# A change to a kernel

A Trainium2 kernel in Tile for eight cores. Each change is traced through the code before it is run; then its result is given, and at the end why.

## The inputs

From the reference program:

~~~python
kernel_name = 'mk_prb_d1_jaxref_r8_6bbae1'
~~~

The reference program's inputs, by name, type and shape, before any split over the cores:

~~~text
L0_attn_x: bfloat16 [32, 256, 128]
L0_attn_Wq: bfloat16 [128, 128]
L0_attn_Wk: bfloat16 [128, 128]
L0_attn_Wv: bfloat16 [128, 128]
L0_attn_Wo: bfloat16 [128, 128]
L0_ffn_ln1_w: bfloat16 [128]
L0_ffn_ln1_b: bfloat16 [128]
L0_ffn_in_proj_w: bfloat16 [384, 128]
L0_ffn_in_proj_b: bfloat16 [384]
L0_ffn_out_proj_w: bfloat16 [128, 128]
L0_ffn_out_proj_b: bfloat16 [128]
L0_ffn_ln2_w: bfloat16 [128]
L0_ffn_ln2_b: bfloat16 [128]
L0_ffn_router_w: bfloat16 [8, 128]
L0_ffn_w1: bfloat16 [8, 128, 256]
L0_ffn_w2: bfloat16 [8, 256, 128]
~~~

## The kernel

This version passes the check below. Parts that the changes do not touch are left out, as marked.

~~~python
import ml_dtypes
import numpy as np
import concourse.bass as bass
import concourse.tile as tile
from concourse import mybir
BF = mybir.dt.bfloat16
F32 = mybir.dt.float32
I32 = mybir.dt.int32
ALU = mybir.AluOpType
ACTF = mybir.ActivationFunctionType
AX = mybir.AxisListType
EPS = 1e-5
SH_A = 40.0
SH_B = 32.0
NEG = -30000.0
LIM = 1e32
def input_shard_spec():
    return {}
def _const_table():
    row = np.arange(128)
    ident = np.eye(128, dtype=np.float32)
# ... lines 22 to 24 left out
    maskb = np.where(s[None, :] >= t[:, None], 0.0, NEG).astype(np.float32)
# ... lines 26 to 29 left out
def kernel(tc: tile.TileContext, ins: dict, outs: list) -> None:
# ... lines 31 to 34 left out
    a_loc = nc.dram_tensor("a_loc", [4, 256, 128], BF, kind="Internal")
# ... lines 36 to 40 left out
    ):
        def psm(shape, dt, name):
            return pp.tile(shape, dt, name=name, tag="m", bufs=3)
        def pss(shape, dt, name):
            return pp.tile(shape, dt, name=name, tag="s", bufs=2)
        def psa(shape, dt, name):
            return pp.tile(shape, dt, name=name, tag="a", bufs=1)
# ... lines 48 to 50 left out
        xb = cp.tile([128, 8, 128], BF, name="xb")
# ... lines 52 to 62 left out
        ident = cbf[:, 0:128]
# ... lines 64 to 66 left out
        maskb = cbf[:, 268:780]
# ... lines 68 to 70 left out
        w1 = cp.tile([128, 8, 256], BF, name="w1")
        w2 = cp.tile([128, 16, 128], BF, name="w2")
# ... lines 73 to 91 left out
        tok = cp.tile([128, 4, 2, 48, 32], BF, name="tok")
# ... lines 93 to 98 left out
        vb = cp.tile([128, 8, 16, 9], BF, name="vb")
# ... lines 100 to 119 left out
        ra = cp.tile([128, 24], F32, name="ra")
# ... lines 121 to 135 left out
        whi = cp.tile([128, 384], BF, name="whi")
        wlo = cp.tile([128, 256], BF, name="wlo")
# ... lines 138 to 140 left out
        nc.vector.tensor_tensor(out=wlo[:], in0=wccf, in1=whi[:, 0:256], op=ALU.subtract)
        xta = cp.tile([128, 8, 128], BF, name="xta")
        def a_xt(lo, n):
            tp = psm([128, n, 128], BF, "tpa")
            for i in range(n):
                nc.tensor.transpose(tp[:, i, :], xa[:, (lo + i) // 2, (lo + i) % 2, :], ident)
            nc.scalar.copy(out=xta[:, lo:lo + n, :], in_=tp[:])
# ... lines 148 to 199 stand in the diff
            rk = wp.tile([128, 16], F32, name="rk")
            nc.vector.tensor_scalar(out=rk[:], in0=kvs[:], scalar1=1e-30, scalar2=None, op0=ALU.max)
            nc.vector.reciprocal(out=rk[:], in_=rk[:])
            u = wp.tile([128, 2, 16], F32, name="u")
            w = wp.tile([128, 2, 16], BF, name="w")
            nc.vector.scalar_tensor_tensor(out=u[:], in0=s7[:, :, 16:32], scalar=256.0 / 28.0,
                                           in1=rk[:].unsqueeze(1).to_broadcast([128, 2, 16]), op0=ALU.mult, op1=ALU.mult)
# ... lines 207 to 236 left out
        def a_kt(src, mu, fast=False):
            kt = wp.tile([128, 4, 256], BF, name="kt")
            ktp = psm([128, 4, 256], BF, "ktp")
            for g in range(4):
                for c in range(2):
                    nc.tensor.transpose(ktp[:, g, c * 128:(c + 1) * 128],
                                        src[:, c, 16 + 4 * g:20 + 4 * g, :].rearrange("p h d -> p (h d)"), ident)
            for g in range(4):
                nc.vector.tensor_scalar(out=kt[:, g, :], in0=ktp[:, g, :], scalar1=mu[:, g:g + 1],
                                        scalar2=None, op0=ALU.subtract)
            return kt
        def a_qt(src, eng=None):
            qt = wp.tile([128, 4, 256], BF, name="qt")
            qtp = psm([128, 4, 256], BF, "qtp")
            for g in range(4):
                for c in range(2):
                    nc.tensor.transpose(qtp[:, g, c * 128:(c + 1) * 128],
                                        src[:, c, 4 * g:4 * g + 4, :].rearrange("p h d -> p (h d)"), ident)
            if eng is nc.scalar:
                nc.scalar.copy(out=qt[:], in_=qtp[:])
            else:
                nc.vector.tensor_copy(out=qt[:], in_=qtp[:])
            return qt
        def a_sc(qt, kt, g, hp):
            sp = pss([128, 2, 512], F32, "sp")
            for c in range(2):
                for hh in range(2):
                    r0 = 32 * (2 * hp + hh)
                    nc.tensor.matmul(
                        sp[:, hh, c * 256:(c + 1) * 256],
                        lhsT=kt[r0:r0 + 12, g, c * 128:(c + 1) * 128],
                        rhs=qt[r0:r0 + 12, g, :], start=True, stop=True)
            return sp
        def a_ex(sp, shift):
            pt = wp.tile([128, 2, 512], BF, name="pt", bufs=4)
            nc.scalar.activation(out=pt[:], in_=sp[:], func=ACTF.Exp, scale=0.125, bias=-shift)
            return pt
        def a_av(av, pt, src, g, hp):
            for hh in range(2):
                h = 4 * g + 2 * hp + hh
                for cs in range(2):
                    for c in range(2):
                        nc.tensor.matmul(
                            av[:, cs, h, :],
                            lhsT=pt[:, hh, c * 256 + cs * 128:c * 256 + cs * 128 + 128],
                            rhs=src[:, c, 32 + h, 0:9], start=(c == 0), stop=(c == 1))
        chka = cp.tile([128, 4, 2, 16], F32, name="chka")
        chkb = cp.tile([128, 4, 4, 8], F32, name="chkb")
        def a_norm(av, rc):
            nc.vector.reciprocal(out=rc, in_=av[:, :, :, 8])
# ... lines 287 to 314 stand in the diff
                src = wp.tile([128, 2, 48, 32], BF, name="srcx", bufs=1)
                tokb = tok[:, bass.ds(bi, 1), :, :, :].rearrange("p o c h d -> p (o c) h d")
                nc.vector.tensor_copy(out=src[:, :, 0:32, :], in_=tokb[:, :, 0:32, :])
                nc.vector.tensor_copy(out=src[:, :, 32:48, 0:9], in_=tokb[:, :, 32:48, 0:9])
                mux = wp.tile([128, 4], F32, name="mux", bufs=1)
                nc.vector.tensor_copy(out=mux[:], in_=mus[:, bass.ds(bi, 1), :].rearrange("p o g -> p (o g)"))
                kt = a_kt(src, mux)
                qt = a_qt(src)
                nm = wp.tile([128, 2, 16], F32, name="nm", bufs=1)
                for g in range(4):
                    for hp in range(2):
                        sp = pss([128, 2, 2, 256], F32, "spx")
                        for cs in range(2):
                            for hh in range(2):
                                r0 = 32 * (2 * hp + hh)
                                nc.tensor.matmul(sp[:, hh, cs, :], lhsT=qt[r0:r0 + 12, g, cs * 128:(cs + 1) * 128],
                                                 rhs=kt[r0:r0 + 12, g, :], start=True, stop=True)
                        h0 = 4 * g + 2 * hp
                        nc.vector.tensor_reduce(out=nm[:, :, h0:h0 + 2].rearrange("p c h -> p h c"), in_=sp[:], axis=AX.X, op=ALU.max)
                nmt = wp.tile([128, 2, 16, 32], BF, name="nmt", bufs=1)
                nc.vector.memzero(nmt[:])
                nc.vector.tensor_scalar(out=nmt[:, :, :, 10], in0=nm[:], scalar1=-1.0, scalar2=None, op0=ALU.mult)
                nc.vector.scalar_tensor_tensor(out=nmt[:, :, :, 11], in0=nm[:], scalar=-1.0, in1=nmt[:, :, :, 10],
                                               op0=ALU.mult, op1=ALU.subtract)
                nmp = psm([128, 4, 256], BF, "nmp")
                for g in range(4):
                    for c in range(2):
                        nc.tensor.transpose(nmp[:, g, c * 128:(c + 1) * 128],
                                            nmt[:, c, 4 * g:4 * g + 4, :].rearrange("p h d -> p (h d)"), ident)
                qt2 = wp.tile([128, 4, 256], BF, name="qt2", bufs=1)
                nc.vector.tensor_tensor(out=qt2[:], in0=nmp[:], in1=qt[:], op=ALU.add)
                av = psa([128, 2, 16, 9], F32, "avx")
                for g in range(4):
# ... lines 348 to 354 stand in the diff
                nc.tensor.transpose(tpw[:, i, :], ipw[:, i, :], ident)
            nc.tensor.transpose(tpw[:, 3, :], opw[:], ident)
            nc.tensor.transpose(tpw[:, 4, 0:8], rw[:], ident[0:8, 0:8])
            nc.tensor.transpose(tpw[:, 5, 0:7], vrow[:], ident[0:7, 0:7])
            wts = cp.tile([128, 4, 128], BF, name="wts")
            nc.vector.tensor_copy(out=wts[:], in_=tpw[:, 0:4, :])
            rwt = cp.tile([128, 8], BF, name="rwt")
            nc.vector.tensor_copy(out=rwt[:], in_=tpw[:, 4, 0:8])
            vecf = cp.tile([128, 8], F32, name="vecf")
# ... lines 364 to 366 left out
            m4f = cp.tile([128, 4], F32, name="m4f")
# ... lines 368 to 371 left out
            obias = cp.tile([128, 128], F32, name="obias")
# ... lines 373 to 376 left out
        q4 = cp.tile([128, 4, 1024], BF, name="q4")
        ktb0 = cp.tile([128, 1024], BF, name="ktb0")
        ktb = cp.tile([128, 1024], BF, name="ktb")
        xltf = xlt[:].rearrange("p g t -> p (g t)")
        def b_xt(q, vecf):
            tp = psm([128, 4, 128], BF, "tpb")
            for i in range(4):
                nc.tensor.transpose(tp[:, i, :], xln[:, 4 * q + i, :], ident)
            nc.vector.tensor_scalar(out=xlt[:, 4 * q:4 * q + 4, :], in0=tp[:], scalar1=vecf[:, 0:1], scalar2=vecf[:, 1:2],
                                    op0=ALU.mult, op1=ALU.add)
        def b_qk(q, wts, vecf, m4f):
# ... lines 388 to 395 left out
            nc.vector.tensor_copy(out=ktb0[:, sl], in_=p2[:])
            k3 = ktb0[:, sl].rearrange("p (n s) -> p n s", s=32)
            nc.gpsimd.tensor_tensor(out=ktb[:, sl].rearrange("p (n s) -> p n s", s=32), in0=k3,
                                    in1=k3[:, :, 0:1].to_broadcast([128, 16, 32]), op=ALU.subtract)
        def b_v(q, wts):
            p3 = psm([128, 4, 16, 8], F32, "pv")
            for i in range(4):
                nc.tensor.matmul(p3[:, i, :, :].rearrange("p h d -> p (h d)"), lhsT=xlt[:, 4 * q + i, :], rhs=wts[:, 2, :], start=True, stop=True)
            nc.vector.tensor_copy(out=vb[:, 4 * q:4 * q + 4, :, 0:8], in_=p3[:])
        oln = cp.tile([128, 8, 128], BF, name="oln")
        def b_sc(kq, qq, rp):
            sb_ = pss([128, 2, 4, 128], F32, "sb")
            for r in range(2):
                nc.tensor.matmul(sb_[:, r, :, :].rearrange("p g c -> p (g c)"), lhsT=ident, rhs=maskb, start=True, stop=False,
                                 skip_group_check=True)
            for g in range(4):
                for r in range(2):
                    r0 = 32 * (2 * rp + r)
                    for j in range(4):
                        n0 = (g * 4 + j) * 32
                        nc.tensor.matmul(
                            sb_[32 * j:32 * j + 32, r, g, :].rearrange("p (h s) -> p h s", h=4),
                            lhsT=kq[r0:r0 + 32, n0:n0 + 32], rhs=qq[r0:r0 + 32, :, n0:n0 + 32],
                            start=False, stop=True, tile_position=(r0, 32 * j), skip_group_check=True)
            return sb_
        def b_av(pb, vq, dst, rc, rp):
            ob = psm([128, 4, 8, 9], F32, "ob")
            for g in range(4):
                for h in range(8):
                    for j in range(4):
                        nc.tensor.matmul(ob[32 * j:32 * j + 32, g, h, :], lhsT=pb[32 * j:32 * j + 32, h // 4, g, h % 4, :],
                                         rhs=vq[32 * j:32 * j + 32, g, 8 * rp + h, :], start=True, stop=True,
                                         tile_position=(32 * j, 32 * j))
            nc.vector.reciprocal(out=rc, in_=ob[:, :, :, 8])
            nc.vector.tensor_tensor(out=dst, in0=ob[:, :, :, 0:8], in1=rc.unsqueeze(3).to_broadcast([128, 4, 8, 8]), op=ALU.mult)
        isq8 = float(1.0 / np.sqrt(8.0))
        def b_ex(sb_):
            pb = wp.tile([128, 2, 4, 4, 32], BF, name="pb")
            nc.scalar.activation(out=pb[:].rearrange("p r g h s -> p (r g h s)"),
                                 in_=sb_[:].rearrange("p r g c -> p (r g c)"), func=ACTF.Exp, scale=isq8, bias=-SH_B)
            return pb
        oln4 = oln[:].rearrange("p g (r h d) -> p g r h d", r=2, d=8)
        def b_exact():
            with tc.For_i(0, 2, 1) as gi:
                kq = wp.tile([128, 512], BF, name="kqx", bufs=1)
                qq = wp.tile([128, 4, 512], BF, name="qqx", bufs=1)
                vq = wp.tile([128, 4, 16, 9], BF, name="vqx", bufs=1)
                nc.vector.tensor_copy(out=kq[:], in_=ktb[:, bass.ds(gi * 512, 512)])
                nc.vector.tensor_copy(out=qq[:], in_=q4[:, :, bass.ds(gi * 512, 512)])
                nc.vector.tensor_copy(out=vq[:], in_=vb[:, bass.ds(gi * 4, 4), :, :])
                for rp in range(2):
                    sb_ = b_sc(kq[:], qq[:], rp)
                    pb = wp.tile([128, 2, 4, 4, 32], BF, name="pb")
                    for r in range(2):
                        s1 = wp.tile([128, 512], F32, name="s1", bufs=1)
                        nc.vector.tensor_copy(out=s1[:], in_=sb_[:, r, :, :].rearrange("p g c -> p (g c)"))
                        s2 = wp.tile([128, 16, 32], F32, name="s2", bufs=1)
                        nc.vector.transpose(out=s2[:].rearrange("p h s -> p (h s)"), in_=s1[:])
                        m1 = wp.tile([128, 16], F32, name="m1", bufs=1)
                        nc.vector.tensor_reduce(out=m1[:], in_=s2[:], axis=AX.X, op=ALU.max)
                        nc.vector.tensor_tensor(out=s2[:], in0=s2[:], in1=m1[:].unsqueeze(2).to_broadcast([128, 16, 32]), op=ALU.subtract)
                        p1 = wp.tile([128, 512], BF, name="p1", bufs=1)
                        nc.scalar.activation(out=p1[:], in_=s2[:].rearrange("p h s -> p (h s)"), func=ACTF.Exp, scale=isq8)
                        nc.vector.transpose(out=pb[:, r, :, :, :].rearrange("p g h s -> p (g h s)"), in_=p1[:])
                    rcx = wp.tile([128, 4, 8], F32, name="rcy", bufs=1)
                    b_av(pb, vq[:], oln4[:, bass.ds(gi * 4, 4), rp, :, :], rcx[:], rp)
        x1 = cp.tile([128, 8, 128], F32, name="x1")
        h2t = cp.tile([128, 8, 128], BF, name="h2t")
        ge = cp.tile([128, 8, 8], F32, name="ge")
        stx = cp.tile([128, 8, 6], F32, name="stx")
        mvx = cp.tile([128, 8, 2], F32, name="mvx")
        olt = cp.tile([128, 8, 128], BF, name="olt")
        h2 = cp.tile([128, 8, 128], BF, name="h2")
# ... lines 469 to 479 stand in the diff
            nc.vector.tensor_tensor(out=x1[:, 4 * q:4 * q + 4, :], in0=p[:], in1=xnb[:, 4 * q:4 * q + 4, :], op=ALU.add)
        def m_norm(q):
            s = slice(4 * q, 4 * q + 4)
            for i in range(4 * q, 4 * q + 4):
                nc.vector.bn_stats(out=stx[:, i, :], in_=x1[:, i, :])
                nc.vector.bn_aggr(out=mvx[:, i, :], in_=stx[:, i, :])
            nc.vector.tensor_scalar(out=vx[:, s], in0=mvx[:, s, 1], scalar1=EPS, scalar2=None, op0=ALU.add)
            rsqrt(rx[:, s], vx[:, s], 4, f"rx{q}")
            for i in range(4 * q, 4 * q + 4):
                nc.vector.tensor_scalar(out=h2[:, i, :], in0=x1[:, i, :], scalar1=mvx[:, i, 0:1], scalar2=rx[:, i:i + 1],
                                        op0=ALU.subtract, op1=ALU.mult)
        def m_t(q, vecf):
            tp = psm([128, 4, 128], BF, "tph")
            for i in range(4):
                nc.tensor.transpose(tp[:, i, :], h2[:, 4 * q + i, :], ident)
            nc.vector.tensor_scalar(out=h2t[:, 4 * q:4 * q + 4, :], in0=tp[:], scalar1=vecf[:, 2:3], scalar2=vecf[:, 3:4],
                                    op0=ALU.mult, op1=ALU.add)
# ... lines 497 to 499 left out
        def m_router1(rwt):
            lp = psm([128, 8, 8], F32, "lp")
            for i in range(8):
                nc.tensor.matmul(lp[:, i, :], lhsT=h2t[:, i, :], rhs=rwt[:], start=True, stop=True)
            nc.vector.tensor_copy(out=lg[:], in_=lp[:])
            lm = cp.tile([128, 8], F32, name="lm")
            nc.vector.tensor_reduce(out=lm[:], in_=lg[:], axis=AX.X, op=ALU.max)
            nc.vector.tensor_tensor(out=ls[:], in0=lg[:], in1=bc8(lm[:]), op=ALU.subtract)
            nc.scalar.activation(out=ge[:], in_=ls[:], func=ACTF.Exp)
        def m_router2():
# ... lines 510 to 512 left out
            nc.vector.scalar_tensor_tensor(out=l2[:], in0=eq[:], scalar=-1e30, in1=ls[:], op0=ALU.mult, op1=ALU.add)
            t2 = cp.tile([128, 8], F32, name="t2")
            nc.vector.tensor_reduce(out=t2[:], in_=l2[:], axis=AX.X, op=ALU.max)
            nc.vector.tensor_tensor(out=eq[:], in0=ls[:], in1=bc8(t2[:]), op=ALU.is_ge)
            gs = cp.tile([128, 8], F32, name="gs")
            nc.vector.tensor_reduce(out=gs[:], in_=ge[:], axis=AX.X, op=ALU.add)
# ... lines 519 to 582 stand in the diff
        def sc(i):
            if i < len(steps):
                kind, p, q, r = steps[i]
                if kind == "a":
# ... lines 587 to 649 stand in the diff
            with tc.collective(replica_groups=[list(range(8))], shared_outs=[a_all[:]], sems=1) as cc:
                (recv,) = cc.sems
                inc = cc.remote_dma_broadcast_einops(
                    a_all[:].flatten(), a_loc[:].flatten(), remote_sem=recv, rearrange="R (b S c) -> S (R b c)", sizes={"b": 4})
                cc.wait_inc(recv, inc, acquire=[a_all[:]])
            for j in range(4):
# ... lines 656 to 669 stand in the diff
~~~

## The check

Each version is built for the chip and then run in the instruction-level simulator with its race detector on. The run must end, and the outputs must be finite and agree with the reference within bounds. A version can fail by a data race, a semaphore race, a deadlock, NaN or inf, wrong values, a read of memory that it has not written, or a refusal by the build. The simulator fills memory that was never written with NaN and refuses most reads of bytes that still belong to an earlier tile. Tile gives a tile its slot at its first write; tiles of one tag take their slots in the order in which the code first writes them, while other ready work may be reordered; a deadlock over slots is found when the kernel is built.

## Change 1, to the kernel above

~~~diff
--- before.py
+++ after.py
@@ -148,52 +148,61 @@
         a_xt(0, 2)
         a_xt(2, 4)
         a_xt(6, 2)
-        stb = cp.tile([128, 8, 6], F32, name="stb")
-        mvb = cp.tile([128, 8, 2], F32, name="mvb")
+        sumb = cp.tile([128, 2, 8], F32, name="sumb")
+        mvb = cp.tile([128, 2, 8], F32, name="mvb")
+        msq = cp.tile([128, 8], F32, name="msq")
+        junk = cp.tile([128, 128], F32, name="junk")
         xln = cp.tile([128, 8, 128], BF, name="xln")
         xnb = cp.tile([128, 8, 128], F32, name="xnb")
         nmr = cp.tile([128, 8], F32, name="nmr")
         def b_stats(i):
-            nc.vector.bn_stats(out=stb[:, i, :], in_=xb[:, i, :])
-            nc.vector.bn_aggr(out=mvb[:, i, :], in_=stb[:, i, :])
+            nc.scalar.activation(out=junk[:], in_=xb[:, i, :], func=ACTF.Identity, accum_out=sumb[:, 0, i:i + 1])
+            nc.scalar.activation(out=junk[:], in_=xb[:, i, :], func=ACTF.Square, accum_out=sumb[:, 1, i:i + 1])
         def norms():
-            vv = mvb[:, :, 1]
+            vv = mvb[:, 1, :]
+            nc.vector.tensor_scalar(out=mvb[:, 0, :], in0=sumb[:, 0, :], scalar1=1.0 / 128, scalar2=None, op0=ALU.mult)
+            nc.vector.tensor_tensor(out=msq[:], in0=mvb[:, 0, :], in1=mvb[:, 0, :], op=ALU.mult)
+            nc.vector.scalar_tensor_tensor(out=vv, in0=sumb[:, 1, :], scalar=1.0 / 128, in1=msq[:], op0=ALU.mult, op1=ALU.subtract)
             nc.vector.tensor_scalar(out=va[:, 2:8], in0=mva[:, 2:8, 1], scalar1=EPS, scalar2=None, op0=ALU.add)
             nc.vector.tensor_scalar(out=va[:, 8:16], in0=vv, scalar1=EPS, scalar2=None, op0=ALU.add)
             nc.vector.tensor_scalar(out=va[:, 16:24], in0=vv, scalar1=1.0 + EPS, scalar2=EPS * EPS, op0=ALU.mult, op1=ALU.add)
             rsqrt(ra[:, 2:24], va[:, 2:24], 22, "r1")
-            nc.vector.scalar_tensor_tensor(out=nmr[:], in0=mvb[:, :, 0], scalar=-1.0, in1=ra[:, 16:24], op0=ALU.mult, op1=ALU.mult)
+            nc.vector.scalar_tensor_tensor(out=nmr[:], in0=mvb[:, 0, :], scalar=-1.0, in1=ra[:, 16:24], op0=ALU.mult, op1=ALU.mult)
             for i in range(8):
                 if i % 2:
                     nc.scalar.activation(out=xln[:, i, :], in_=xb[:, i, :], func=ACTF.Identity, scale=ra[:, 16 + i:17 + i], bias=nmr[:, i:i + 1])
                 else:
-                    nc.vector.tensor_scalar(out=xln[:, i, :], in0=xb[:, i, :], scalar1=mvb[:, i, 0:1], scalar2=ra[:, 16 + i:17 + i],
+                    nc.vector.tensor_scalar(out=xln[:, i, :], in0=xb[:, i, :], scalar1=mvb[:, 0, i:i + 1], scalar2=ra[:, 16 + i:17 + i],
                                             op0=ALU.subtract, op1=ALU.mult)
         def b_xnb(obias):
             for i in range(8):
-                nc.gpsimd.tensor_scalar(out=xnb[:, i, :], in0=xb[:, i, :], scalar1=mvb[:, i, 0:1], scalar2=ra[:, 8 + i:9 + i],
+                nc.gpsimd.tensor_scalar(out=xnb[:, i, :], in0=xb[:, i, :], scalar1=mvb[:, 0, i:i + 1], scalar2=ra[:, 8 + i:9 + i],
                                         op0=ALU.subtract, op1=ALU.mult)
             nc.gpsimd.tensor_tensor(out=xnb[:], in0=xnb[:], in1=obias[:].unsqueeze(1).to_broadcast([128, 8, 128]), op=ALU.add)
         c7 = 1.0 / 7
         sq7 = cp.tile([128, 4, 2, 32], F32, name="sq7")
-        def a_qkv(b):
-            sq = wp.tile([128, 2, 256], F32, name="sq")
-            for c in range(2):
-                i = 2 * b + c
-                qp = psm([128, 384], F32, "qp")
-                nc.tensor.matmul(qp[:], lhsT=xta[:, i, :], rhs=whi[:], start=True, stop=False)
-                nc.tensor.matmul(qp[:, 0:256], lhsT=xta[:, i, :], rhs=wlo[:], start=False, stop=True)
-                nc.scalar.activation(out=sq[:, c, :], in_=qp[:, 0:256], func=ACTF.Square, scale=ra[:, i:i + 1])
-                nc.vector.tensor_scalar(
-                    out=tok[:, b, c, :, 0:8], in0=qp[:].rearrange("p (h d) -> p h d", d=8),
-                    scalar1=ra[:, i:i + 1], scalar2=None, op0=ALU.mult,
-                )
+        sqs = {}
+        def a_qkv(b, c):
+            if c == 0:
+                sqs[b] = wp.tile([128, 2, 256], F32, name="sq")
+            sq = sqs[b]
+            i = 2 * b + c
+            qp = psm([128, 384], F32, "qp")
+            nc.tensor.matmul(qp[:], lhsT=xta[:, i, :], rhs=whi[:], start=True, stop=False)
+            nc.tensor.matmul(qp[:, 0:256], lhsT=xta[:, i, :], rhs=wlo[:], start=False, stop=True)
+            nc.scalar.activation(out=sq[:, c, :], in_=qp[:, 0:256], func=ACTF.Square, scale=ra[:, i:i + 1])
+            nc.vector.tensor_scalar(
+                out=tok[:, b, c, :, 0:8], in0=qp[:].rearrange("p (h d) -> p h d", d=8),
+                scalar1=ra[:, i:i + 1], scalar2=None, op0=ALU.mult,
+            )
+        def a_var(b):
+            sq = sqs[b]
             s7 = sq7[:, b, :, :]
             nc.vector.tensor_reduce(out=s7.rearrange("p c h -> p (c h)"), in_=sq[:].rearrange("p c (h d) -> p (c h) d", d=8), axis=AX.X, op=ALU.add)
             nc.vector.tensor_scalar(out=tok[:, b, :, 16:32, 8], in0=s7[:, :, 16:32], scalar1=c7, scalar2=None, op0=ALU.mult)
-            return s7
         mus = cp.tile([128, 4, 4], F32, name="mus")
-        def a_mu1(b, s7, eng):
+        def a_mu1(b, eng):
+            s7 = sq7[:, b, :, :]
             kvs = psm([128, 16], F32, "kvs")
             for c in range(2):
                 nc.tensor.matmul(kvs[:], lhsT=onesb[:], rhs=tok[:, b, c, 16:32, 8], start=(c == 0), stop=(c == 1))
@@ -287,28 +296,32 @@
             ao = wp.tile([128, 2, 16, 8], BF, name="ao")
             nc.vector.tensor_tensor(out=ao[:], in0=av[:, :, :, 0:8], in1=rc.unsqueeze(3).to_broadcast([128, 2, 16, 8]), op=ALU.mult)
             return ao
-        def a_out(ao, dst):
+        def a_tr(ao):
             aop = psm([128, 2, 128], BF, "aop")
             for c in range(2):
                 nc.tensor.transpose(aop[:, c, :], ao[:, c, :, :].rearrange("p h d -> p (h d)"), ident)
             aot = wp.tile([128, 2, 128], BF, name="aot")
             nc.vector.tensor_copy(out=aot[:], in_=aop[:])
+            return aot
+        def a_wo(aot, dst):
             yp = psm([128, 2, 128], F32, "yp")
             for c in range(2):
                 nc.tensor.matmul(yp[:, c, :], lhsT=aot[:, c, :], rhs=wo[:], start=True, stop=True)
             ya = wp.tile([128, 2, 128], BF, name="ya")
             nc.vector.tensor_copy(out=ya[:], in_=yp[:])
             nc.sync.dma_start(out=dst, in_=ya[:])
-        def unsafe_flag(rc, name):
+        def count_safe(rc, name):
             cm = cp.tile([128, 128], F32, name=name + "cm")
-            nc.vector.reciprocal(out=cm[:], in_=rc)
-            nc.vector.tensor_tensor(out=cm[:], in0=cm[:], in1=rc, op=ALU.add)
+            nc.vector.tensor_scalar(out=cm[:], in0=rc, scalar1=1.0 / LIM, scalar2=None, op0=ALU.is_ge)
+            nc.vector.scalar_tensor_tensor(out=cm[:], in0=rc, scalar=LIM, in1=cm[:], op0=ALU.is_le, op1=ALU.mult)
             cs = cp.tile([128, 1], F32, name=name + "cs")
             nc.vector.tensor_reduce(out=cs[:], in_=cm[:], axis=AX.X, op=ALU.add)
+            return cs
+        def read_flag(cs, name):
             cps = psm([1, 1], F32, name + "cps")
             nc.tensor.matmul(cps[:], lhsT=cs[:], rhs=onesf[:], start=True, stop=True)
             fl = cp.tile([1, 1], I32, name=name + "fl")
-            nc.vector.tensor_scalar(out=fl[:], in0=cps[:], scalar1=LIM, scalar2=0.0, op0=ALU.is_le, op1=ALU.is_equal)
+            nc.vector.tensor_scalar(out=fl[:], in0=cps[:], scalar1=128.0 * 128.0, scalar2=None, op0=ALU.not_equal)
             return nc.values_load(fl[0:1, 0:1], min_val=0, max_val=1)
         def a_exact():
             with tc.For_i(0, 4, 1) as bi:
@@ -348,7 +361,7 @@
                     for hp in range(2):
                         a_av(av, a_ex(a_sc(qt2, kt, g, hp), 0.0), src, g, hp)
                 rcx = wp.tile([128, 2, 16], F32, name="rcx", bufs=1)
-                a_out(a_norm(av, rcx[:]), a_loc[bass.ds(bi, 1), :, :].rearrange("o (p c) f -> p (o c) f", c=2))
+                a_wo(a_tr(a_norm(av, rcx[:])), a_loc[bass.ds(bi, 1), :, :].rearrange("o (p c) f -> p (o c) f", c=2))
         def b_weights():
             tpw = psm([128, 6, 128], BF, "tpw")
             for i in range(3):
@@ -469,11 +482,12 @@
         vx = cp.tile([128, 8], F32, name="vx")
         rx = cp.tile([128, 8], F32, name="rx")
         lg = cp.tile([128, 8, 8], F32, name="lg")
-        def m_proj(q, wts):
+        def m_tr(q):
             tp = psm([128, 4, 128], BF, "tpo")
             for i in range(4):
                 nc.tensor.transpose(tp[:, i, :], oln[:, 4 * q + i, :], ident)
             nc.vector.tensor_copy(out=olt[:, 4 * q:4 * q + 4, :], in_=tp[:])
+        def m_proj(q, wts):
             p = psm([128, 4, 128], F32, "po")
             for i in range(4):
                 nc.tensor.matmul(p[:, i, :], lhsT=olt[:, 4 * q + i, :], rhs=wts[:, 3, :], start=True, stop=True)
@@ -519,64 +533,74 @@
             nc.vector.reciprocal(out=gs[:], in_=gs[:])
             nc.vector.tensor_tensor(out=ge[:], in0=ge[:], in1=eq[:], op=ALU.mult)
             nc.vector.tensor_tensor(out=ge[:], in0=ge[:], in1=bc8(gs[:]), op=ALU.mult)
+        PE, ACT = mybir.EngineType.PE, mybir.EngineType.Activation
         qks = {}
         ws = {}
-        s7s = {}
         W = {}
-        def prep_q(b):
-            s7s[b] = a_qkv(b)
-        def prep_1(b, eng):
-            ws[b] = a_mu1(b, s7s[b], eng)
-        def prep_2(b):
+        def mu1(b):
+            ws[b] = a_mu1(b, nc.vector)
+        def mu2(b):
             a_mu2(b, ws[b])
-        def prep_k(b):
-            qks[b] = [None, a_kt(tok[:, b], mus[:, b, :])]
-        def prep_t(b, eng=None):
-            qks[b][0] = a_qt(tok[:, b], eng)
-        prep_q(0)
+        def pk(b):
+            qks.setdefault(b, [None, None])[1] = a_kt(tok[:, b], mus[:, b, :])
+        def pq(b, eng=None):
+            qks.setdefault(b, [None, None])[0] = a_qt(tok[:, b], eng)
+        a_qkv(0, 0)
+        a_qkv(0, 1)
+        a_var(0)
+        mu1(0)
+        mu2(0)
+        pq(0, nc.scalar)
+        pk(0)
         for i in range(2, 8):
             a_stats(i)
-        prep_1(0, nc.vector)
-        prep_2(0)
-        prep_k(0)
-        prep_t(0, nc.scalar)
         for i in range(8):
             b_stats(i)
         norms()
-        def f_w():
-            W["wts"], W["rwt"], W["vecf"], W["obias"], W["m4f"] = b_weights()
+        W["wts"], W["rwt"], W["vecf"], W["obias"], W["m4f"] = b_weights()
+        b_xnb(W["obias"])
+        def qkv(b, c):
+            return lambda: a_qkv(b, c)
+        fb = {}
+        def f_count():
+            fb["cs"] = count_safe(chkb[:].rearrange("p u g h -> p (u g h)"), "fb")
         def f_ifb():
-            flag = unsafe_flag(chkb[:].rearrange("p u g h -> p (u g h)"), "fb")
-            with tc.If(flag != 0, preferred_fallthrough_block=False):
+            flag = read_flag(fb["cs"], "fb")
+            with tc.If(flag != 0, label="fbl"):
                 b_exact()
+        hint = tc.mark_branch_hint_location
         fill = {
-            0: [f_w, lambda: prep_q(1)],
-            1: [lambda: prep_1(1, nc.vector), lambda: b_xnb(W["obias"])],
-            2: [lambda: prep_2(1), lambda: b_xt(0, W["vecf"])],
-            3: [lambda: prep_k(1), lambda: b_xt(1, W["vecf"])],
-            4: [lambda: prep_t(1), lambda: b_qk(0, W["wts"], W["vecf"], W["m4f"])],
-            5: [lambda: b_qk(1, W["wts"], W["vecf"], W["m4f"])],
-            6: [lambda: b_v(0, W["wts"])],
-            7: [lambda: b_v(1, W["wts"])],
-            13: [lambda: prep_q(2)],
-            14: [lambda: prep_1(2, nc.vector)],
-            15: [lambda: prep_2(2)],
-            16: [lambda: prep_k(2)],
-            17: [lambda: prep_t(2)],
-            18: [f_ifb, lambda: m_proj(0, W["wts"])],
-            19: [lambda: m_proj(1, W["wts"])],
-            20: [lambda: m_norm(0), lambda: prep_q(3)],
-            21: [lambda: m_norm(1), lambda: prep_1(3, nc.vector)],
-            22: [lambda: prep_2(3)],
-            23: [lambda: prep_k(3)],
-            24: [lambda: prep_t(3)],
-            25: [lambda: m_t(0, W["vecf"])],
-            26: [lambda: m_t(1, W["vecf"])],
-            27: [lambda: m_router1(W["rwt"])],
-            29: [m_router2],
+            0: [qkv(1, 0)],
+            1: [qkv(1, 1), lambda: a_var(1)],
+            2: [lambda: b_xt(0, W["vecf"])],
+            3: [lambda: mu1(1)],
+            4: [lambda: mu2(1), lambda: pk(1)],
+            5: [lambda: pq(1), lambda: b_xt(1, W["vecf"])],
+            7: [lambda: b_qk(0, W["wts"], W["vecf"], W["m4f"])],
+            8: [lambda: b_v(0, W["wts"])],
+            9: [lambda: b_qk(1, W["wts"], W["vecf"], W["m4f"])],
+            10: [lambda: b_v(1, W["wts"])],
+            11: [qkv(2, 0)],
+            12: [qkv(2, 1), lambda: a_var(2)],
+            14: [lambda: mu1(2)],
+            16: [lambda: mu2(2), lambda: pk(2)],
+            17: [lambda: pq(2)],
+            18: [lambda: hint("fbl", engines=[PE])],
+            19: [f_count, qkv(3, 0)],
+            20: [qkv(3, 1), lambda: a_var(3), f_ifb],
+            21: [lambda: m_tr(0)],
+            22: [lambda: m_tr(1), lambda: mu1(3)],
+            23: [lambda: m_proj(0, W["wts"])],
+            24: [lambda: mu2(3), lambda: pk(3), lambda: m_proj(1, W["wts"])],
+            25: [lambda: pq(3), lambda: m_norm(0)],
+            26: [lambda: m_norm(1)],
+            28: [lambda: m_t(0, W["vecf"])],
+            29: [lambda: m_t(1, W["vecf"])],
+            31: [lambda: m_router1(W["rwt"])],
+            33: [m_router2],
         }
         steps = [("a", b, g, hp) for b in range(4) for g in range(4) for hp in range(2)]
-        for k, at in enumerate((10, 12, 14, 16)):
+        for k, at in enumerate((13, 15, 16, 18)):
             steps.insert(at, ("b", k // 2, k % 2, k))
         sps = {}
         avs = {}
@@ -587,63 +611,79 @@
                     sps[i] = a_sc(*qks[p], q, r)
                 else:
                     sps[i] = b_sc(ktb[:, 512 * p:512 * p + 512], q4[:, :, 512 * p:512 * p + 512], q)
-        sc(0)
-        sc(1)
-        for i, (kind, p, q, r) in enumerate(steps):
-            if kind == "a":
-                pt = a_ex(sps.pop(i), SH_A)
-            else:
-                pt = b_ex(sps.pop(i))
-            sc(i + 2)
-            if kind == "a":
-                if q == 0 and r == 0:
-                    avs[p] = psa([128, 2, 16, 9], F32, "av")
-                a_av(avs[p], pt, tok[:, p], q, r)
-                if q == 3 and r == 1:
-                    ao = a_norm(avs[p], chka[:, p, :, :])
-                    a_out(ao, a_loc[p, :, :].rearrange("(p c) f -> p c f", c=2))
-            else:
-                b_av(pt, vb[:, 4 * p:4 * p + 4, :, :], oln4[:, 4 * p:4 * p + 4, q, :, :], chkb[:, r, :, :], q)
-            for f in fill.get(i, []):
-                f()
+        later = {}
+        def fin_a(i, p):
+            ao = a_norm(avs[p], chka[:, p, :, :])
+            def tr():
+                aot = a_tr(ao)
+                later.setdefault(i + 2, []).append(lambda: a_wo(aot, a_loc[p, :, :].rearrange("(p c) f -> p c f", c=2)))
+            later.setdefault(i + 1, []).append(tr)
         res = cp.tile([128, 8, 128], F32, name="res")
-        nc.gpsimd.tensor_tensor(out=res[:], in0=x1[:], in1=xb[:], op=ALU.add)
         hid = cp.tile([128, 16, 1024], BF, name="hid")
         h2f = h2t[:].rearrange("p g t -> p (g t)")
         fin = cp.tile([128, 8, 128], BF, name="fin")
-        every = cp.tile([128, 2, 8, 512], BF, name="every")
+        every = cp.tile([128, 8, 1024], BF, name="every")
         xr = cp.tile([128, 8, 128], BF, name="xr")
-        def expert_h(q, e):
-            hp_ = pss([128, 2, 512], F32, "hp")
-            for k in range(2):
-                nc.tensor.matmul(hp_[:, k, :], lhsT=w1[:, e, k * 128:k * 128 + 128],
-                                 rhs=h2f[:, 512 * q:512 * q + 512], start=True, stop=True)
-            nc.scalar.activation(out=hid[:, 2 * e:2 * e + 2, 512 * q:512 * q + 512], in_=hp_[:], func=ACTF.Gelu)
-        def expert_y(q, e):
-            ep = psm([128, 4, 128], F32, "ep")
-            for i4 in range(4):
-                i = 4 * q + i4
-                for k in range(2):
-                    nc.tensor.matmul(ep[:, i4, :], lhsT=hid[:, 2 * e + k, i * 128:i * 128 + 128], rhs=w2[:, 2 * e + k, :],
-                                     start=(k == 0), stop=(k == 1))
-            for i4 in range(4):
-                i = 4 * q + i4
-                nc.vector.scalar_tensor_tensor(out=res[:, i, :], in0=ep[:, i4, :], scalar=ge[:, i, e:e + 1],
-                                               in1=res[:, i, :], op0=ALU.mult, op1=ALU.add)
-        def gather(t):
-            ev = every[:, t, :, :]
+        chunks = ((0, 4), (4, 2), (6, 2))
+        def expert_h(q, u):
+            i0, n = chunks[q]
+            ne = 4 // n
+            hp_ = pss([128, 2 * ne, 128 * n], F32, "hp")
+            for k in range(2 * ne):
+                e = ne * u + k // 2
+                nc.tensor.matmul(hp_[:, k, :], lhsT=w1[:, e, (k % 2) * 128:(k % 2) * 128 + 128],
+                                 rhs=h2f[:, 128 * i0:128 * (i0 + n)], start=True, stop=True)
+            nc.scalar.activation(out=hid[:, 2 * ne * u:2 * ne * u + 2 * ne, 128 * i0:128 * (i0 + n)], in_=hp_[:], func=ACTF.Gelu)
+        def expert_p(q, u):
+            i0, n = chunks[q]
+            ne = 4 // n
+            ep = psm([128, ne, n, 128], F32, "ep")
+            for de in range(ne):
+                e = ne * u + de
+                for di in range(n):
+                    i = i0 + di
+                    for k in range(2):
+                        nc.tensor.matmul(ep[:, de, di, :], lhsT=hid[:, 2 * e + k, i * 128:i * 128 + 128], rhs=w2[:, 2 * e + k, :],
+                                         start=(k == 0), stop=(k == 1))
+            return ep
+        def expert_s(q, u, ep, last):
+            i0, n = chunks[q]
+            ne = 4 // n
+            for de in range(ne):
+                e = ne * u + de
+                for di in range(n):
+                    i = i0 + di
+                    dst = fin if last and de == ne - 1 else res
+                    nc.vector.scalar_tensor_tensor(out=dst[:, i, :], in0=ep[:, de, di, :], scalar=ge[:, i, e:e + 1],
+                                                   in1=res[:, i, :], op0=ALU.mult, op1=ALU.add)
+        def expert_g(q, u, ep):
+            i0, n = chunks[q]
+            ne = 4 // n
+            yg = wp.tile([128, ne, n, 128], BF, name="yg")
+            g = ge[:, i0:i0 + n, ne * u:ne * u + ne].rearrange("p i e -> p e i")
+            nc.vector.tensor_tensor(out=yg[:], in0=ep[:], in1=g.unsqueeze(3).to_broadcast([128, ne, n, 128]), op=ALU.mult)
+            return yg
+        def expert_a(q, u, yg, acc, first, last):
+            i0, n = chunks[q]
+            ne = 4 // n
+            for de in range(ne):
+                nc.tensor.matmul(acc[:], lhsT=ident, rhs=yg[:, de, :, :].rearrange("p i f -> p (i f)"),
+                                 start=first and de == 0, stop=last and de == ne - 1)
+        def gather(q):
+            i0, n = chunks[q]
+            ev = every[:, :, 128 * i0:128 * (i0 + n)]
             with tc.collective(replica_groups=[list(range(8))], shared_outs=[ev], sems=1) as cc:
                 (recv,) = cc.sems
                 inc = cc.remote_dma_broadcast_einops(
-                    ev, fin[:, 4 * t:4 * t + 4, :].rearrange("p g f -> p (g f)"), remote_sem=recv, repeat="R p f -> S p R f")
+                    ev, fin[:, i0:i0 + n, :].rearrange("p g f -> p (g f)"), remote_sem=recv, repeat="R p f -> S p R f")
                 cc.wait_inc(recv, inc, acquire=[ev])
             for j in range(4):
-                nc.sync.dma_start(
-                    out=out[:, :, :].rearrange("s (r j g) f -> j s r (g f)", j=4, g=8)[j, :, :, 512 * t:512 * t + 512],
-                    in_=every[32 * j:32 * j + 32, t, :, :])
-        def exchange_a():
-            flag = unsafe_flag(chka[:].rearrange("p b c h -> p (b c h)"), "fa")
-            with tc.If(flag != 0, preferred_fallthrough_block=False):
+                (nc.scalar if q == 2 and j % 2 else nc.sync).dma_start(
+                    out=out[:, :, :].rearrange("s (r j g) f -> j s r (g f)", j=4, g=8)[j, :, :, 128 * i0:128 * (i0 + n)],
+                    in_=every[32 * j:32 * j + 32, :, 128 * i0:128 * (i0 + n)])
+        def exchange_a(cs):
+            flag = read_flag(cs, "fa")
+            with tc.If(flag != 0, label="fal"):
                 a_exact()
                 dummy = wp.tile([1, 1], F32, name="dummy", bufs=1)
                 nc.scalar.activation(out=dummy[:], in_=onesf[0:1, :], func=ACTF.Gelu)
@@ -656,14 +696,62 @@
                 nc.sync.dma_start(
                     out=xr[32 * j:32 * j + 32, :, :],
                     in_=a_all[:, :, 8 * j:8 * j + 8, :].rearrange("r b n f -> (r b) n f"))
-        for q in range(2):
-            expert_h(q, 0)
-            for e in range(8):
-                if e < 7:
-                    expert_h(q, e + 1)
-                expert_y(q, e)
-                if q == 0 and e == 2:
-                    exchange_a()
-            eng = nc.vector if q else nc.gpsimd
-            eng.tensor_tensor(out=fin[:, 4 * q:4 * q + 4, :], in0=res[:, 4 * q:4 * q + 4, :], in1=xr[:, 4 * q:4 * q + 4, :], op=ALU.add)
-            gather(q)
+            nc.gpsimd.tensor_tensor(out=res[:, 4:8, :], in0=res[:, 4:8, :], in1=xr[:, 4:8, :], op=ALU.add)
+        with tc.manual_schedule(engines={PE, ACT}):
+            sc(0)
+            sc(1)
+            for i, (kind, p, q, r) in enumerate(steps):
+                pt = a_ex(sps.pop(i), SH_A) if kind == "a" else b_ex(sps.pop(i))
+                sc(i + 2)
+                if kind == "a":
+                    if q == 0 and r == 0:
+                        avs[p] = psa([128, 2, 16, 9], F32, "av")
+                    a_av(avs[p], pt, tok[:, p], q, r)
+                    if q == 3 and r == 1:
+                        fin_a(i, p)
+                else:
+                    b_av(pt, vb[:, 4 * p:4 * p + 4, :, :], oln4[:, 4 * p:4 * p + 4, q, :, :], chkb[:, r, :, :], q)
+                for f in later.pop(i, []) + fill.get(i, []):
+                    f()
+            nc.gpsimd.tensor_tensor(out=res[:], in0=x1[:], in1=xb[:], op=ALU.add)
+            cs = count_safe(chka[:].rearrange("p b c h -> p (b c h)"), "fa")
+            units = [(q, u) for q in range(3) for u in range(8 if q == 0 else 4)]
+            npe = (3, 1, 1)
+            acc = {}
+            pend = []
+            def flush():
+                while pend:
+                    pend.pop(0)()
+            def add_acc(q):
+                i0, n = chunks[q]
+                rs = res[:, i0:i0 + n, :].rearrange("p i f -> p (i f)")
+                nc.vector.tensor_tensor(out=rs, in0=acc[q][:], in1=rs, op=ALU.add)
+            expert_h(*units[0])
+            for t, (q, u) in enumerate(units):
+                nu = 8 if q == 0 else 4
+                i0, n = chunks[q]
+                if t + 1 < len(units):
+                    expert_h(*units[t + 1])
+                ep = expert_p(q, u)
+                flush()
+                if u < npe[q]:
+                    if u == 0:
+                        acc[q] = psa([128, 128 * n], F32, "acc")
+                    yg = expert_g(q, u, ep)
+                    def accumulate(q=q, u=u, yg=yg):
+                        expert_a(q, u, yg, acc[q], u == 0, u == npe[q] - 1)
+                        if u == npe[q] - 1:
+                            add_acc(q)
+                    pend.append(accumulate)
+                else:
+                    expert_s(q, u, ep, q > 0 and u == nu - 1)
+                for f in later.pop(len(steps) + t, []):
+                    f()
+                if t == 1:
+                    hint("fal", engines=[PE])
+                if t == 4:
+                    exchange_a(cs)
+                if u == nu - 1:
+                    if q == 0:
+                        nc.gpsimd.tensor_tensor(out=fin[:, 0:4, :], in0=res[:, 0:4, :], in1=xr[:, 0:4, :], op=ALU.add)
+                    gather(q)
~~~

### Trace

**Step 1, the diff in order.**
- Statistics of xb: `bn_stats`/`bn_aggr` give way to two ScalarE activations with `accum_out` into `sumb`. `mvb` becomes [128,2,8], and `junk` and `msq` are new.
- `a_qkv` is split per c, with `a_var` and the dict `sqs`. `a_mu1` reads `sq7[:, b]` itself.
- `a_out` is split into `a_tr`/`a_wo`. `unsafe_flag` becomes `count_safe`/`read_flag` (tag "m").
- `m_proj` is split into `m_tr`/`m_proj`.
- The fill table and b insertions (13, 15, 16, 18) are new. The b fallback If moves to trip 20, with a label and hint.
- The expert part uses three chunks, `ep` (tag "m"), `acc` (tag "a"), `hp` (tag "s") and `every` [128,8,1024].
- The main loop and experts run under `tc.manual_schedule(engines={PE, ACT})`.

**Step 2, statistics.** Does `mvb` hold the right numbers? `sumb[:, 0]` times 1/128 is the mean. `sumb[:, 1]/128 - msq` is E[x²] − mean². `norms()` writes `mvb[:, 0, :]` and `vv` before `va` reads them. All of `sumb` is written by `b_stats(0..7)` beforehand. `b_xnb` reads `mvb[:, 0, i:i + 1]`, a [128,1] scalar, after `norms()`. `junk` is rewritten 16 times on one engine and never read. The Trainium skill's ScalarE activation-table page gives an accumulator output summed along the free dim. It does not say whether a fresh instruction starts from zero, so that point stays a small risk.

**Step 3, the step list.** There are 32 a-steps plus four insertions, 36 in all. Positions 0–12 are a0–a12, 13 is b0, 14 is a13, 15 and 16 are b1 and b2, 17 is a14, 18 is b3, 19 is a15, 20 is a16 and 35 is a31.
- First use of batch 1: step 8, whose `sc(8)` runs at i=6. `pq(1)` is at 5, `pk(1)` at 4.
- Batch 2: step 20, `sc(20)` at i=18. `pk(2)` is at 16, `pq(2)` at 17.
- Batch 3: a24 at step 28, `sc(28)` at i=26. `pq(3)` is at 25.
- b0: `sc(13)` at i=11, and `b_qk(0)` at 7. b2: `sc(16)` at i=14, and `b_qk(1)` at 9. `b_v(1)` at 10 precedes its use.

Every operand is written under its name before its read.

**Step 4, flags.** `cm` is 1 where 1/LIM ≤ rc ≤ LIM, otherwise 0; NaN compares false. The row sum is at most 128 and the total 16384, exact in fp32, so `not_equal` 16384 flags anything unsafe. `f_count` at 19 follows b3 at 18, so all of `chkb` is written. The count on `chka` follows step 35's `a_norm`.

**Step 5, experts.** Chunk 0 has n=4, ne=1 and 8 units; `acc[0]` takes e=0..2, flushed at t=1, 2, 3, and `add_acc(0)` runs at t=3. Chunks 1 and 2 have n=2, ne=2 and 4 units; `acc` takes e=0,1, and the last unit writes e=7 into `fin`. By then `res[:, 4:8, :]` already contains `xr` from `exchange_a` at t=4. Chunk 0 adds `xr` in its own `fin` line. Each expert is counted once. `fin_a(35)` leaves closures at 36 and 37, popped at t=0 and t=1.

`acc[0]` is [128,512] F32, one bank, first written at t=1 after step 35's `a_norm` has read `av`, so tag "a" turns over. `hp` for n=2 is [128,4,256] F32; each 1 KiB matmul stays within one bank, and its groups close at once with `start=True, stop=True`.

**Step 6, the exchange If at t=4.** `a_exact` needs tags "s", "a" and "m". `expert_h(units[5])` has just been issued, but its Gelu is inside `expert_h`, ahead of the If in ACT order. `add_acc(0)` stands at t=3, so "a" can be freed. Nothing needed to release a slot stands after this If.

**Step 7, the b fallback If at i=20.** Which "s" tiles are live there? The tag is `pp.tile(shape, dt, name=name, tag="s", bufs=2)`. By hand:
- i=19: `a_ex(sps.pop(19))`, then `sc(21)` writes sps[21].
- i=20: `a_ex(sps.pop(20))`, then `sc(22)` writes sps[22]. Then `a_av`, `qkv(3, 1)`, `a_var(3)` and `f_ifb`.

At `f_ifb` both slots hold sps[21] and sps[22]. Their only readers are `a_ex(sps.pop(21))` and `a_ex(sps.pop(22))`, in trips 21 and 22, after the If. Inside the If, `b_exact` calls `b_sc`, whose first line is `pss([128, 2, 4, 128], F32, "sb")`, a third tile of tag "s". Its first write must wait for sps[21] to be released.

**Step 8, can the readers run ahead of the If?** The earlier code had the same shape: at i=18, sps[19] and sps[20] were live while `b_exact` needed "s". There ACT's order was the scheduler's to choose, so the two Exp activations, already ready and writing `pt` with bufs=4, could be hoisted before the If.

Now the loop stands under `tc.manual_schedule(engines={PE, ACT})`, so on its plain meaning ACT keeps written order. `b_exact` contains `nc.scalar.activation(out=p1[:], ...)`, so ACT itself must pass the If before `a_ex(21)`. The block is scheduled as a unit and cannot be interleaved with outside work. The cycle is: "sb" in the If waits for sps[21]'s release; that release waits for `a_ex(21)`; ACT places `a_ex(21)` after the If. Whether the branch is taken at run time does not matter, since slots are assigned at build.

**Step 9, does anything break the cycle?** No third "s" slot exists. PSUM is full: three banks for "m", two slots of two banks for "s" and one for "a" make eight. The exact meaning of `manual_schedule` is not printed, and a weaker reading that lets ACT move work across the If would remove the cycle.

**Step 10, weighing.** Indices, flags, expert sums and the exchange If hold. The slot cycle at the trip-20 If is met at build on every run, ahead of any value check; the `accum_out` start value is a lesser risk. The forecast is a deadlock over the two "s" slots, found when the kernel is built. The doubt is how strictly ACT order is kept around the If.

Verdict before the run: it deadlocks (chance of passing: 33 in 100).

### Result

The version deadlocked.

~~~text
concourse.bass_interp.DeadlockException: Deadlock detected!
Tile sb_1629 (needed by I-1610, BassTileConditionalBlock from kernel.py::569) is waiting for a slot of tag 's' of pool 'ps' (bufs=2); all of that tag's slots are held by sp_1537, sp_1566.
If the tiles on a line above must be live at the same time, raise bufs= for their tag or give some of them another tag.
Core 0, ins I-2006, InstActivation from kernel.py::281 deadlocked waiting for instruction I-1610, BassTileConditionalBlock from kernel.py::569 to start in instruction I-2006
Core 0, ins I-2008, InstMatmult from kernel.py::274 deadlocked waiting for instruction I-1610, BassTileConditionalBlock from kernel.py::569 to start in instruction I-2008
Core 0, ins I-2008, InstMatmult from kernel.py::274 deadlocked waiting for instruction I-1818, InstMatmult from kernel.py::422 to start in instruction I-2008
Core 0, ins I-2009, InstMatmult from kernel.py::274 deadlocked waiting for instruction I-1818, InstMatmult from kernel.py::422 to start in instruction I-2009
Core 0, ins I-2009, InstMatmult from kernel.py::274 deadlocked waiting for instruction I-2008, InstMatmult from kernel.py::274 to start in instruction I-2009
Core 0, ins I-2010, InstMatmult from kernel.py::274 deadlocked waiting for instruction I-2009, InstMatmult from kernel.py::274 to start in instruction I-2010
Core 0, ins I-2011, InstMatmult from kernel.py::274 deadlocked waiting for instruction I-1818, Inst
~~~

## Trying a fix

Steps 7 and 8 found this: sp_1537 and sp_1566 are sps[21] and sps[22], sb_1629 is the fallback's first tile, and I-2006 is the Exp that waits for block I-1610. A repair must place both Exps before the If; tag "s" cannot grow in a full PSUM.

~~~diff
--- before.py
+++ after.py
@@ -566,4 +566,6 @@
             fb["cs"] = count_safe(chkb[:].rearrange("p u g h -> p (u g h)"), "fb")
         def f_ifb():
+            for k in (21, 22):
+                early[k] = a_ex(sps.pop(k), SH_A)
             flag = read_flag(fb["cs"], "fb")
             with tc.If(flag != 0, label="fbl"):
@@ -604,4 +606,5 @@
             steps.insert(at, ("b", k // 2, k % 2, k))
         sps = {}
+        early = {}
         avs = {}
         def sc(i):
@@ -702,5 +705,8 @@
             sc(1)
             for i, (kind, p, q, r) in enumerate(steps):
-                pt = a_ex(sps.pop(i), SH_A) if kind == "a" else b_ex(sps.pop(i))
+                if i in early:
+                    pt = early.pop(i)
+                else:
+                    pt = a_ex(sps.pop(i), SH_A) if kind == "a" else b_ex(sps.pop(i))
                 sc(i + 2)
                 if kind == "a":
~~~

Steps 21 and 22 are both a-steps, and their scores are written before f_ifb runs, so both "s" slots are free when the If begins. Two pt tiles then live across it, within bufs=4, and b_exact uses no pt. Tag "m" has no live tile there, and the live av is not wanted by b_exact. What remains is a fault hidden behind the build stop, in the exchange If or the expert part, which the count of slots does not show. Chance of passing: 77 in 100.

The patched version passed the check.

The patched version passed, so the build ends and the values agree; it was not run on a chip. The patch cures the fault and lets both Exps pass only ahead of the If. The cause's "must place both Exps before the If" is false: the branch could also split each sb tile into two one-bank tiles of tag "m". Drawing those tiles from tag "m" as they stand would not do: an sb tile takes two banks, an "m" slot has one, and PSUM is full. No run tested one Exp alone.

## Why change 1 failed

A tile takes its slot at its first write, and a conditional block is scheduled as one unit. A tile first written inside the block therefore cannot wait for a reader that a fixed engine order puts behind it. The check's text gives the slot rule, and the message shows the ACT order. The earlier kernel also had two live "s" tiles at its trip-18 If, but no manual schedule held ACT there, so the ready Exps could go first.

On a chip. The build stops while the instructions are being ordered, so no program exists and nothing reaches a chip.

The trace in hindsight. The forecast of a deadlock was right, and steps 7 and 8 decide it. The trip numbers, the 36 steps and the eight PSUM banks recount correctly. Step 7's list of trip 20 leaves out the `a_tr` closure that `later` holds from trip 19 and that runs before the fills; of the PSUM tags it draws on "m" only, so the count of "s" stands.

Step 8 took `manual_schedule` "on its plain meaning", a guess that step 9 admitted; the result bears it out for ACT. Step 2 left the start value of `accum_out` open. The patched version keeps those lines and its values agree with the reference, so in the simulator that risk did not materialise. Step 6's finding that the exchange If has no such cycle holds too, since the patched version leaves that If as it was and builds.

To carry over. When a loop is put under a fixed engine order, count at each conditional block the tiles of every tag still live whose readers that order puts after it: where they fill `bufs`, the block can first write no tile of that tag.
